# A change to a kernel

A Trainium2 kernel in Tile for eight cores. Each change is traced through the code before it is run; then its result is given, and at the end why.

## The inputs

From the reference program:

~~~python
kernel_name = 'mk_adj_resnorm_d1_adj_1024_871dae'
_drawn_inputs = setup_float32
def setup_float32(seed: int = 0):
    np.random.seed(seed)
    _w = jnp.asarray
    def _rec_inputs():
        import jax
        import jax.numpy as jnp
        _gk = jax.random.key(0)
        x = -0.0002928 + 1 * jax.random.normal(jax.random.fold_in(_gk, 1), (4096, 1024), jnp.float32)
        _a = jax.random.bernoulli(jax.random.fold_in(_gk, 2), 0.00195312, (4096, 4096))
        _af = _a.astype(jnp.float32)
        adj = _af
        return x, adj
    x, adj = _rec_inputs()
    def _L0_gnn_setup():
        import jax, jax.numpy as jnp
        import numpy as np
        N = 4096
        D_IN = 1024
        H = 16
        DH = D_IN // H
        ALPHA = 0.2
        MASK_VAL = -65500.0
        key = jax.random.key(0)
        ks = jax.random.split(key, 7)
        x = jax.random.normal(ks[0], (N, D_IN), dtype=jnp.float32)
        adj = jax.random.randint(ks[1], (N, N), 0, 2).astype(jnp.float32)
        s = 1.0 / np.sqrt(D_IN)
        W_seq = jax.random.normal(ks[2], (D_IN, D_IN), dtype=jnp.float32) * s
        a1 = jax.random.normal(ks[3], (DH,), dtype=jnp.float32) / np.sqrt(DH)
        a2 = jax.random.normal(ks[4], (DH,), dtype=jnp.float32) / np.sqrt(DH)
        W_out = jax.random.normal(ks[5], (D_IN, D_IN), dtype=jnp.float32) * s
        b_out = jax.random.normal(ks[6], (D_IN,), dtype=jnp.float32) * 0.01
        return {'x': x, 'adj': adj, 'W_seq': W_seq, 'a1': a1, 'a2': a2, 'W_out': W_out, 'b_out': b_out}
    _L0_gnn_all = _L0_gnn_setup()
    _L0_gnn_in = {k: v for k, v in _L0_gnn_all.items() if k in ('W_seq', 'a1', 'a2', 'W_out', 'b_out', )}
    del _L0_gnn_all
    return {
        "x": x,
        "adj": adj,
        "L0_gnn_W_seq": _L0_gnn_in["W_seq"],
        "L0_gnn_a1": _L0_gnn_in["a1"],
        "L0_gnn_a2": _L0_gnn_in["a2"],
        "L0_gnn_W_out": _L0_gnn_in["W_out"],
        "L0_gnn_b_out": _L0_gnn_in["b_out"],
    }
def setup_float32(seed=0):
    import zlib
    import numpy as np
    out = dict(_drawn_inputs(seed))
    spreads = {}
    factors = {'L0_gnn_b_out': 6.668}
    for name, (base, spread) in spreads.items():
        noise = np.random.default_rng([zlib.crc32(name.encode()), seed]).standard_normal(out[name].shape)
        drawn = base * np.exp(spread * noise) if base else spread * noise
        out[name] = jnp.asarray(drawn.astype(out[name].dtype))
    for name, factor in factors.items():
        out[name] = (out[name] * factor).astype(out[name].dtype)
    return out
def setup_inputs():
    return {k: jnp.asarray(v).astype(jnp.bfloat16) for k, v in setup_float32(0).items()}
~~~

## The kernel

This version passes the check below.

~~~python
from collections import deque
import concourse.bass as bass
from concourse import mybir
from concourse.masks import make_identity
from concourse.replica_groups import get_cc_xor_peer_info
ALU = mybir.AluOpType
ACTF = mybir.ActivationFunctionType
AX = mybir.AxisListType
BF = mybir.dt.bfloat16
F32 = mybir.dt.float32
F16 = mybir.dt.float16
U32 = mybir.dt.uint32
U16 = mybir.dt.uint16
N, D, H, DH = 4096, 1024, 16, 64
RT = 4
ET = 9
K = 32
F = D + 2 * H
ALPHA = 0.2
GROUPS = [list(range(8))]
def input_shard_spec():
    r = ("core_a", "core_b", "hbm")
    return {"x": (r, None), "adj": (r, None)}
def _rank0_route(arm):
    rank = arm.logical % 8
    peer = get_cc_xor_peer_info(arm.logical, rank, node_id_4=arm.node_id_4)
    route = dict(pid=peer.peer_pid, routing_id=peer.peer_routing_id, dma_engine_mask=peer.peer_dma_mask)
    return rank, route
def _arrivals_at_rank0():
    return sum(bin(get_cc_xor_peer_info(r, r, node_id_4=0).peer_dma_mask).count("1") for r in range(8))
def kernel(tc, ins, outs):
    nc = tc.nc
    x, adj = ins["x"], ins["adj"]
    w_seq, w_out = ins["L0_gnn_W_seq"], ins["L0_gnn_W_out"]
    a1, a2, b_out = ins["L0_gnn_a1"], ins["L0_gnn_a2"], ins["L0_gnn_b_out"]
    out = outs[0]
    table = nc.dram_tensor("seq_table", [8, 512, F], U16)
    table_rows = table[:, :, :].flatten().rearrange("(a b) -> a b", b=F)
    lands = [nc.dram_tensor(f"land{t}", [8, 128, D], BF) for t in range(RT)]
    on0 = nc.sync.partition_id() == 0
    ET_ = mybir.EngineType
    ordered = {ET_.PE, ET_.Activation, ET_.DVE, ET_.Pool}
    with (
        tc.sbuf_pool(name="const", bufs=1) as cp,
        tc.sbuf_pool(name="work", bufs=1) as wp,
        tc.psum_pool(name="big", bufs=3) as pb,
        tc.psum_pool(name="small", bufs=2) as ps,
        tc.manual_schedule(engines=ordered),
    ):
        nc.scalar.preload_act_table_set("natural_log_exp_and_others")
        xt = [cp.tile([128, D], BF, name=f"x{t}") for t in range(RT)]
        wseq = wp.tile([128, 8, D], BF, name="wseq", tag="b16", bufs=2)
        WT = wp.tile([128, 8, 8, 128], BF, name="WT", tag="b16", bufs=2)
        ad = [wp.tile([128, N], BF, name=f"ad{t}", tag="b8", bufs=10) for t in range(RT)]
        wv = w_seq[:, :].rearrange("(k p) n -> p k n", p=128)
        def load_x(t):
            nc.sync.dma_start(out=xt[t][:], in_=x[t * 128:(t + 1) * 128, :])
        def load_adj(t):
            nc.sync.dma_start(out=ad[t][:], in_=adj[t * 128:(t + 1) * 128, :])
        acol = cp.tile([128, 2], BF, name="acol")
        load_adj(0)
        load_x(0)
        for q in range(4):
            nc.sync.dma_start(out=wseq[:, 2 * q:2 * q + 2, :], in_=wv[:, 2 * q:2 * q + 2, :])
            if q == 0:
                for i, av in enumerate((a1, a2)):
                    for hh in range(2):
                        nc.sync.dma_start(out=acol[hh * DH:(hh + 1) * DH, i:i + 1], in_=av[:].unsqueeze(1))
        for t in range(1, RT):
            load_x(t)
        for t in range(1, RT):
            load_adj(t)
        bo = cp.tile([2, D], BF, name="bo")
        nc.vector.memset(bo[:], 1.0)
        nc.scalar.dma_start(out=bo[0:1, :], in_=b_out[:].unsqueeze(0))
        ident = cp.tile([128, 128], BF, name="ident")
        make_identity(nc, ident[:])
        ablk = cp.tile([128, 2, 2], BF, name="ablk")
        nc.vector.memset(ablk[:], 0.0)
        seg_iota = cp.tile([128, 256], BF, name="seg_iota")
        nc.gpsimd.iota(seg_iota[:], [[1, 256]], base=1, channel_multiplier=0, allow_small_or_imprecise_dtypes=True)
        seg_base = cp.tile([128, 16, 8], F32, name="seg_base")
        nc.gpsimd.iota(seg_base[:], [[256, 16], [0, 8]], base=0, channel_multiplier=0, allow_small_or_imprecise_dtypes=True)
        upper = cp.tile([128, 128], BF, name="upper")
        nc.gpsimd.memset(upper[:], 1.0)
        nc.gpsimd.affine_select(out=upper[:], in_=upper[:], compare_op=ALU.is_gt, fill=0.0, base=0, pattern=[[1, 128]], channel_multiplier=-1)
        iota_e = cp.tile([128, ET * 128], F16, name="iota_e")
        nc.gpsimd.iota(iota_e[:], [[1, ET * 128]], base=0, channel_multiplier=0, allow_small_or_imprecise_dtypes=True)
        iota_k = cp.tile([128, K], F32, name="iota_k")
        nc.gpsimd.iota(iota_k[:], [[1, K]], base=0, channel_multiplier=0, allow_small_or_imprecise_dtypes=True)
        epos = cp.tile([128, ET], F32, name="epos")
        nc.gpsimd.iota(epos[:], [[128, ET]], base=0, channel_multiplier=1, allow_small_or_imprecise_dtypes=True)
        ones_r = cp.tile([2, 128], BF, name="ones_r")
        nc.vector.memset(ones_r[:], 1.0)
        ones32 = cp.tile([32, 128], F32, name="ones32")
        nc.vector.memset(ones32[:], 1.0)
        identf = cp.tile([128, 128], F32, name="identf")
        nc.vector.tensor_copy(identf[:], ident[:])
        V = cp.tile([128, RT, K + 1 + H], F32, name="V")
        mine = cp.tile([128, RT, F], U16, name="mine")
        s2v = mine[:, :, D:F].bitcast(F32)
        s2own = cp.tile([128, RT, H], F32, name="s2own")
        s2all = cp.tile([128, 8, RT, H], F32, name="s2all")
        wa = cp.tile([128, 8, 2, 8, 2], BF, name="wa")
        wout = wp.tile([128, 8, D], BF, name="wout", tag="b16", bufs=2)
        xT = [None] * RT
        def x_transpose(t):
            pt = ps.tile([128, 8, 128], BF, name="sm")
            for k in range(8):
                nc.tensor.transpose(pt[:, k, :], xt[t][:, k * 128:(k + 1) * 128], ident[:])
            xT[t] = wp.tile([128, 8, 128], BF, name=f"xT{t}")
            nc.scalar.copy(xT[t][:], pt[:])
        def fold_scores(fill):
            pwa = ps.tile([128, 8, 8, 2, 2], F32, name="sm")
            for g in range(4):
                pt = pb.tile([128, 2, 8, 128], BF, name="mm")
                for kk in range(2):
                    for c in range(8):
                        nc.tensor.transpose(pt[:, kk, c, :], wseq[:, 2 * g + kk, c * 128:(c + 1) * 128], ident[:])
                nc.scalar.copy(WT[:, 2 * g, :, :], pt[:, 0, :, :])
                nc.scalar.copy(WT[:, 2 * g + 1, :, :], pt[:, 1, :, :])
                if g:
                    fold_mm(pwa, g - 1)
            project_seq(0)
            fold_mm(pwa, 3)
            for q in range(2):
                nc.vector.tensor_copy(wa[:, :, q, :, :], pwa[:, :, :, q, :])
        def fold_mm(pwa, g):
            for k in (2 * g, 2 * g + 1):
                for c in range(8):
                    nc.tensor.matmul(pwa[:, k, c, :, :].rearrange("p a b -> p (a b)"), WT[:, k, c, :], ablk[:].rearrange("p a b -> p (a b)"), start=True, stop=True)
        def project_seq(t):
            sq = pb.tile([128, D], F32, name="mm")
            for k in range(8):
                for hf in range(2):
                    nc.tensor.matmul(sq[:, hf * 512:(hf + 1) * 512], xT[t][:, k, :], wseq[:, k, hf * 512:(hf + 1) * 512], start=(k == 0), stop=(k == 7))
            dst = mine[:, t, 0:D].bitcast(BF)
            nc.scalar.copy(dst.rearrange("p (d h) -> p h d", h=H), sq[:].rearrange("p (h d) -> p h d", h=H))
        def project_scores(t):
            sp = ps.tile([128, 2, H], F32, name="sm")
            for k in range(8):
                nc.tensor.matmul(sp[:].rearrange("p a b -> p (a b)"), xT[t][:, k, :], wa[:, k, :, :, :].rearrange("p q c b -> p (q c b)"), start=(k == 0), stop=(k == 7))
            nc.scalar.copy(s2v[:, t, :], sp[:, 1, :])
            nc.scalar.copy(s2own[:, t, :], sp[:, 1, :])
            nc.scalar.copy(V[:, t, K + 1:], sp[:, 0, :])
        st = [dict() for _ in range(RT)]
        s1e = [cp.tile([128, ET, H], F32, name=f"s1e{t}") for t in range(RT)]
        jidx = [cp.tile([128, ET], U32, name=f"ji{t}") for t in range(RT)]
        onehot = [cp.tile([128, ET, 128], BF, name=f"oh{t}") for t in range(RT)]
        def encode(t, eng, lo=0, hi=16):
            e3 = ad[t][:].rearrange("p (s c) -> p s c", s=16)[:, lo:hi, :]
            eng.tensor_tensor(e3, e3, seg_iota[:].unsqueeze(1).to_broadcast([128, hi - lo, 256]), ALU.mult)
        def segment(t, s):
            if s == 0:
                st[t]["sl"] = wp.tile([128, 16, 8], F32, name="sl", bufs=2)
            nc.vector.max(st[t]["sl"][:, s, :], ad[t][:, s * 256:(s + 1) * 256])
        def slots(t):
            sl = st[t]["sl"]
            mk = wp.tile([128, 16, 8], F32, name="mk", bufs=2)
            deg = wp.tile([128, 1], F32, name="deg", bufs=2)
            degb = wp.tile([128, 1], BF, name="degb", bufs=2)
            half = wp.tile([128, 1], F32, name="half", bufs=2)
            nc.vector.tensor_scalar(mk[:], sl[:], 0.0, None, ALU.is_gt)
            yield 1
            nc.vector.tensor_reduce(deg[:], mk[:].rearrange("p a b -> p (a b)"), AX.X, ALU.add)
            nc.vector.tensor_tensor(mk[:], mk[:], seg_base[:], ALU.mult)
            nc.vector.tensor_copy(degb[:], deg[:])
            nc.vector.tensor_tensor(sl[:], sl[:], mk[:], ALU.add)
            nc.vector.tensor_scalar(half[:], deg[:], 0.5, -0.5, ALU.mult, ALU.add)
            st[t].update(degb=degb, half=half)
            yield 1
            cur = sl[:].rearrange("p a b -> p (a b)")
            for r in range(K // 8):
                nc.vector.max(V[:, t, 8 * r:8 * r + 8], cur)
                yield 1
                if r < K // 8 - 1:
                    nx = wp.tile([128, 128], F32, name="nx", bufs=2)
                    nc.vector.match_replace(nx[:], V[:, t, 8 * r:8 * r + 8], cur, 0.0)
                    cur = nx[:]
                    yield 1
        def ranges(t):
            half = st[t]["half"]
            po = ps.tile([128, 512], F32, name="sm")
            nc.tensor.matmul(po[:, 0:1], upper[:], st[t]["degb"][:], start=True, stop=True)
            yield 1
            nmid = wp.tile([128, 1], F32, name="nmid", bufs=2)
            nc.vector.scalar_tensor_tensor(nmid[:], po[:, 0:1], -1.0, half[:], ALU.mult, ALU.subtract)
            nc.vector.tensor_copy(V[:, t, K:K + 1], po[:, 0:1])
            dist = wp.tile([128, ET * 128], F16, name="dist", bufs=2)
            nc.scalar.activation(dist[:], iota_e[:], ACTF.Abs, bias=nmid[:])
            vh = wp.tile([128, 2, K + 1 + H], BF, name="vh", bufs=2)
            yield 1
            nc.vector.tensor_copy(vh[:, 0, :], V[:, t, :])
            yield 1
            nc.vector.tensor_tensor(vh[:, 1, :], V[:, t, :], vh[:, 0, :], ALU.subtract)
            yield 3
            OT = wp.tile([128, ET, 128], BF, name="OT", bufs=2)
            nc.vector.tensor_scalar(OT[:].rearrange("p a b -> p (a b)"), dist[:], half[:], None, ALU.is_le)
            st[t].update(OT=OT, vh=vh)
        def spread(t):
            OT, vh = st[t]["OT"], st[t]["vh"]
            ev = ps.tile([128, ET, K + 1 + H], F32, name="sm")
            for e in range(ET):
                for q in range(2):
                    nc.tensor.matmul(ev[:, e, :], OT[:, e, :], vh[:, q, :], start=(q == 0), stop=(q == 1))
            pt = pb.tile([128, 2048], BF, name="mm")
            for e in range(ET):
                nc.tensor.transpose(pt[:, e * 128:(e + 1) * 128], OT[:, e, :], ident[:])
            nc.scalar.copy(s1e[t][:], ev[:, :, K + 1:])
            nc.scalar.copy(onehot[t][:].rearrange("p a b -> p (a b)"), pt[:, 0:ET * 128])
            st[t]["ev"] = ev
            yield 5
        def pick(t):
            ev = st[t]["ev"]
            ke = wp.tile([128, ET], F32, name="ke", bufs=2)
            nc.vector.tensor_tensor(ke[:], epos[:], ev[:, :, K], ALU.subtract)
            yield 1
            sel = wp.tile([128, ET, K], F32, name="sel", bufs=2)
            nc.vector.tensor_tensor(sel[:], iota_k[:].unsqueeze(1).to_broadcast([128, ET, K]), ke[:].unsqueeze(2).to_broadcast([128, ET, K]), ALU.is_equal)
            yield 1
            nc.vector.tensor_tensor(sel[:], sel[:], ev[:, :, 0:K], ALU.mult)
            yield 1
            jf = wp.tile([128, ET], F32, name="jf", bufs=2)
            nc.vector.tensor_reduce(jf[:], sel[:], AX.X, ALU.add)
            yield 1
            nc.vector.tensor_scalar(jidx[t][:], jf[:], 1.0, 0.0, ALU.subtract, ALU.max)
        mbc = cp.tile([128, 2 * H], F32, name="mbc")
        def score_range():
            mm2 = wp.tile([128, 2, H], F32, name="mm2")
            s2r = s2all[:].rearrange("p r t h -> p h (r t)")
            nc.vector.tensor_reduce(mm2[:, 1, :], s2r, AX.X, ALU.min)
            nc.vector.tensor_reduce(mm2[:, 0, :], s2r, AX.X, ALU.max)
            nc.vector.tensor_scalar(mm2[:, 1, :], mm2[:, 1, :], -1.0, None, ALU.mult)
            pm = ps.tile([32, 128], F32, name="sm")
            nc.tensor.transpose(pm[:], mm2[:].rearrange("p a b -> p (a b)"), identf[:])
            yield 3
            mx = wp.tile([32, 1], F32, name="mx")
            nc.vector.tensor_reduce(mx[:], pm[:], AX.X, ALU.max)
            yield 1
            dg = wp.tile([32, 32], F32, name="dg")
            nc.vector.tensor_scalar(dg[:], identf[0:32, 0:32], mx[:], None, ALU.mult)
            pm2 = ps.tile([128, 32], F32, name="sm")
            nc.tensor.matmul(pm2[:], ones32[:], dg[:], start=True, stop=True)
            yield 3
            nc.vector.tensor_copy(mbc[:], pm2[:])
        CH = 3
        def gathers(t):
            gs = []
            for c in range(ET // CH):
                G = wp.tile([128, CH, F], U16, name="G", tag="b8", bufs=10)
                for q in range(CH):
                    e = CH * c + q
                    nc.gpsimd.indirect_dma_start(G[:, q, :], None, table_rows, bass.IndirectOffsetOnAxis(ap=jidx[t][:, e:e + 1], axis=0), bounds_check=N - 1, oob_is_err=False)
                gs.append(G)
            st[t]["gs"] = gs
        def weigh(t):
            u = wp.tile([128, ET, H], F32, name="u", bufs=2)
            lm = wp.tile([128, ET, H], F32, name="lm", bufs=2)
            nc.vector.tensor_tensor(lm[:], s1e[t][:], mbc[:, 0:H].unsqueeze(1).to_broadcast([128, ET, H]), ALU.add)
            nc.vector.scalar_tensor_tensor(lm[:], lm[:], ALPHA, lm[:], ALU.mult, ALU.max)
            w = wp.tile([128, ET, H], BF, name="w", bufs=3)
            for c, G in enumerate(st[t]["gs"]):
                sl = slice(CH * c, CH * c + CH)
                nc.vector.tensor_tensor(u[:, sl, :], G[:, :, D:F].bitcast(F32), s1e[t][:, sl, :], ALU.add)
            nc.vector.scalar_tensor_tensor(u[:], u[:], ALPHA, u[:], ALU.mult, ALU.max)
            nc.vector.tensor_tensor(u[:], u[:], lm[:], ALU.subtract)
            nc.scalar.activation(w[:], u[:], ACTF.Exp)
            st[t]["w"] = w
        def attend(t, c):
            if c == 0:
                st[t]["acc"] = pb.tile([128, D], F32, name="mm")
                st[t]["den"] = ps.tile([128, H], F32, name="sm")
            acc, den, w, G = st[t]["acc"], st[t]["den"], st[t]["w"], st[t]["gs"][c]
            for q in range(CH):
                e = CH * c + q
                gv = G[:, q, 0:D].bitcast(BF).rearrange("p (d h) -> p d h", h=H)
                nc.vector.tensor_tensor(gv, gv, w[:, e, :].unsqueeze(1).to_broadcast([128, DH, H]), ALU.mult)
                for hf in range(2):
                    nc.tensor.matmul(acc[:, hf * 512:(hf + 1) * 512], onehot[t][:, e, :], G[:, q, hf * 512:(hf + 1) * 512].bitcast(BF), start=(e == 0), stop=(e == ET - 1))
                nc.tensor.matmul(den[:], onehot[t][:, e, :], w[:, e, :], start=(e == 0), stop=(e == ET - 1))
        def normalize(t):
            rd = wp.tile([128, H], F32, name="rd", bufs=2)
            nc.vector.tensor_scalar(rd[:], st[t]["den"][:], 1e-30, None, ALU.max)
            nc.vector.reciprocal(rd[:], rd[:])
            hid = wp.tile([128, D], BF, name="hid", bufs=2)
            nc.vector.tensor_tensor(hid[:].rearrange("p (h d) -> p d h", h=H), st[t]["acc"][:].rearrange("p (d h) -> p d h", h=H), rd[:].unsqueeze(1).to_broadcast([128, DH, H]), ALU.mult)
            pt = ps.tile([128, 8, 128], BF, name="sm")
            for k in range(8):
                nc.tensor.transpose(pt[:, k, :], hid[:, k * 128:(k + 1) * 128], ident[:])
            hT = wp.tile([128, 8, 128], BF, name="hT", bufs=2)
            nc.scalar.copy(hT[:], pt[:])
            st[t]["hT"] = hT
        def outproj(t):
            hT = st[t]["hT"]
            po = pb.tile([128, D], F32, name="mm")
            for k in range(8):
                for hf in range(2):
                    nc.tensor.matmul(po[:, hf * 512:(hf + 1) * 512], hT[:, k, :], wout[:, k, hf * 512:(hf + 1) * 512], start=(k == 0), stop=False)
            for hf in range(2):
                nc.tensor.matmul(po[:, hf * 512:(hf + 1) * 512], ones_r[:], bo[:, hf * 512:(hf + 1) * 512], start=False, stop=True)
            neg = wp.tile([128, D], F32, name="neg")
            nc.scalar.activation(neg[:], po[:], ACTF.Relu, scale=-1.0, bias=1.0)
            ex = wp.tile([128, D], BF, name="ex", bufs=2)
            nc.scalar.activation(ex[:], neg[:], ACTF.Exp, scale=-1.0)
            st[t].update(po=po, ex=ex)
        def residual(t):
            po, ex = st[t]["po"], st[t]["ex"]
            y = wp.tile([128, D], BF, name="y", bufs=2)
            nc.vector.tensor_tensor(y[:], po[:], ex[:], ALU.max)
            sm = wp.tile([128, 4], F32, name="sm4", bufs=2)
            nc.vector.scalar_tensor_tensor(y[:], y[:], 1.0, xt[t][:], ALU.mult, ALU.add, accum_out=sm[:, 0:1])
            nc.vector.tensor_scalar(sm[:, 1:2], sm[:, 0:1], -1.0 / D, None, ALU.mult)
            nc.scalar.activation(ex[:], y[:], ACTF.Square, bias=sm[:, 1:2], accum_out=sm[:, 2:3])
            st[t].update(y=y, sm4=sm)
        def layernorm(t):
            y, sm = st[t]["y"], st[t]["sm4"]
            nc.vector.tensor_scalar(sm[:, 2:3], sm[:, 2:3], 1.0 / D, 1e-5, ALU.mult, ALU.add)
            nc.scalar.activation(sm[:, 2:3], sm[:, 2:3], ACTF.Ln)
            nc.scalar.activation(sm[:, 3:4], sm[:, 2:3], ACTF.Exp, scale=-0.5)
            o = wp.tile([128, D], BF, name="o", bufs=2)
            nc.vector.tensor_scalar(o[:], y[:], sm[:, 1:2], sm[:, 3:4], ALU.add, ALU.mult)
            st[t]["o"] = o
        with tc.collective(replica_groups=GROUPS, shared_outs=[table[:, :, :], s2all[:]], sems=RT + 1) as cc:
            def send(t):
                return cc.remote_dma_broadcast_einops(table[:, t * 128:(t + 1) * 128, :], mine[:, t, :], remote_sem=cc.sems[t], repeat="R p f -> S R p f")
            fillers = deque()
            def fill(n):
                for _ in range(n):
                    if fillers:
                        fillers.popleft()()
            def run(*stages):
                for stage in stages:
                    for n in stage:
                        fill(n)
            def queue_tile(t, enc):
                if enc:
                    for lo in range(0, 16, 4):
                        fillers.append(lambda lo=lo: encode(t, nc.vector, lo, lo + 4))
                for q in range(16):
                    fillers.append(lambda q=q: segment(t, q))
            def project(t):
                project_seq(t)
                project_scores(t)
            x_transpose(0)
            queue_tile(0, True)
            fill(4)
            for hh in range(2):
                nc.vector.tensor_copy(ablk[hh * DH:(hh + 1) * DH, :, hh], acol[hh * DH:(hh + 1) * DH, :])
            fill(99)
            run(slots(0))
            fold_scores(fill)
            queue_tile(1, True)
            project_scores(0)
            inc = send(0)
            encode(2, nc.gpsimd, 0, 8)
            for t in range(1, RT):
                x_transpose(t)
            project(1)
            send(1)
            encode(2, nc.gpsimd, 8, 16)
            project(2)
            send(2)
            encode(3, nc.gpsimd, 0, 8)
            project(3)
            inc2 = cc.remote_dma_broadcast_einops(s2all[:].rearrange("p r t h -> p r (t h)"), s2own[:].rearrange("p t h -> p (t h)"), remote_sem=cc.sems[RT], repeat="R p f -> S p R f")
            send(3)
            encode(3, nc.gpsimd, 8, 16)
            fill(99)
            queue_tile(2, False)
            run(slots(1), ranges(0), spread(0), pick(0))
            fill(99)
            queue_tile(3, False)
            run(slots(2), ranges(1), spread(1), pick(1))
            fill(99)
            cc.wait_inc(cc.sems[RT], inc2, acquire=[s2all[:]])
            rng = score_range()
            fillers.extend([lambda: next(rng, None)] * 4)
            run(slots(3), ranges(2), spread(2), pick(2))
            fill(99)
            run(ranges(3), spread(3), pick(3))
            for t in range(RT):
                cc.wait_inc(cc.sems[t], inc, acquire=[table[:, t * 128:(t + 1) * 128, :]])
        arrivals = _arrivals_at_rank0()
        out_v = out[:, :].rearrange("(r t p) f -> t r p f", t=RT, p=128)
        gathers(0)
        gathers(1)
        nc.gpsimd.dma_start(out=wout[:], in_=w_out[:, :].rearrange("(k p) n -> p k n", p=128))
        with tc.collective(replica_groups=GROUPS, shared_outs=[l[:, :, :] for l in lands], sems=RT) as cc:
            def ship(t):
                for arm in tc.SwitchCoreId([mybir.EngineType.Pool], n=128):
                    _, route = _rank0_route(arm)
                    cc.remote_dma(lands[t][arm.logical % 8, :, :], st[t]["o"][:], remote_sem=cc.sems[t], **route)
            def store(t):
                for arm in tc.SwitchCoreId([mybir.EngineType.Pool], n=128):
                    if arm.logical % 8 == 0:
                        cc.wait_inc(cc.sems[t], arrivals, acquire=[lands[t][:, :, :]])
                nc.sync.dma_start(out=out_v[t], in_=lands[t][:, :, :], cond=on0, cond_hint=True)
            weigh(0)
            for c in range(3):
                attend(0, c)
            gathers(2)
            weigh(1)
            for t in range(RT + 1):
                if t + 1 < RT:
                    attend(t + 1, 0)
                if t < RT:
                    normalize(t)
                for c in (1, 2):
                    if t + 1 < RT:
                        attend(t + 1, c)
                if t == 0:
                    gathers(3)
                if t + 2 < RT:
                    weigh(t + 2)
                if t:
                    residual(t - 1)
                    layernorm(t - 1)
                    if t > 1:
                        store(t - 2)
                    ship(t - 1)
                if t < RT:
                    outproj(t)
            store(RT - 1)
~~~

## The check

Each version is built for the chip and then run in the instruction-level simulator with its race detector on. The run must end, and the outputs must be finite and agree with the reference within bounds. A version can fail by a data race, a semaphore race, a deadlock, NaN or inf, wrong values, a read of memory that it has not written, or a refusal by the build. The simulator fills memory that was never written with NaN and refuses most reads of bytes that still belong to an earlier tile. Tile gives a tile its slot at its first write; tiles of one tag take their slots in the order in which the code first writes them, while other ready work may be reordered; a deadlock over slots is found when the kernel is built. The race detector takes semaphore waits and drains, with what follows from them, as order. Queue order serves between TensorE's matmuls and transposes, except in the row-tile case below; on another engine it does not order a compute instruction's write after an earlier compute instruction's read, whatever the distance. It also counts as data races, when nothing orders them, two engines on one PSUM bank and 32-partition quadrant, reads included; two matmuls from different row tiles of one tiling mode into one bank and quadrant; and two Pool instructions in which different Q7 cores both read or both write the same 16 partitions, the cores being counted from each operand's start partition. A wait on an engine's compute instruction covers its earlier compute instructions. Most reads of SBUF or PSUM bytes last written under another tensor's name are refused, padding included.

## Change 1, to the kernel above

~~~diff
--- before.py
+++ after.py
@@ -27,7 +27,7 @@
     route = dict(pid=peer.peer_pid, routing_id=peer.peer_routing_id, dma_engine_mask=peer.peer_dma_mask)
     return rank, route
 def _arrivals_at_rank0():
-    return sum(bin(get_cc_xor_peer_info(r, r, node_id_4=0).peer_dma_mask).count("1") for r in range(8))
+    return sum(bin(get_cc_xor_peer_info(r, r, node_id_4=0).peer_dma_mask).count("1") for r in range(1, 8))
 def kernel(tc, ins, outs):
     nc = tc.nc
     x, adj = ins["x"], ins["adj"]
@@ -123,6 +123,7 @@
                     fold_mm(pwa, g - 1)
             project_seq(0)
             fold_mm(pwa, 3)
+            fill(4)
             for q in range(2):
                 nc.vector.tensor_copy(wa[:, :, q, :, :], pwa[:, :, :, q, :])
         def fold_mm(pwa, g):
@@ -174,7 +175,7 @@
                 nc.vector.max(V[:, t, 8 * r:8 * r + 8], cur)
                 yield 1
                 if r < K // 8 - 1:
-                    nx = wp.tile([128, 128], F32, name="nx", bufs=2)
+                    nx = wp.tile([128, 128], F32, name="nx", bufs=4)
                     nc.vector.match_replace(nx[:], V[:, t, 8 * r:8 * r + 8], cur, 0.0)
                     cur = nx[:]
                     yield 1
@@ -266,18 +267,17 @@
             nc.vector.tensor_tensor(u[:], u[:], lm[:], ALU.subtract)
             nc.scalar.activation(w[:], u[:], ACTF.Exp)
             st[t]["w"] = w
-        def attend(t, c):
-            if c == 0:
+        def attend(t, e):
+            if e == 0:
                 st[t]["acc"] = pb.tile([128, D], F32, name="mm")
                 st[t]["den"] = ps.tile([128, H], F32, name="sm")
-            acc, den, w, G = st[t]["acc"], st[t]["den"], st[t]["w"], st[t]["gs"][c]
-            for q in range(CH):
-                e = CH * c + q
-                gv = G[:, q, 0:D].bitcast(BF).rearrange("p (d h) -> p d h", h=H)
-                nc.vector.tensor_tensor(gv, gv, w[:, e, :].unsqueeze(1).to_broadcast([128, DH, H]), ALU.mult)
-                for hf in range(2):
-                    nc.tensor.matmul(acc[:, hf * 512:(hf + 1) * 512], onehot[t][:, e, :], G[:, q, hf * 512:(hf + 1) * 512].bitcast(BF), start=(e == 0), stop=(e == ET - 1))
-                nc.tensor.matmul(den[:], onehot[t][:, e, :], w[:, e, :], start=(e == 0), stop=(e == ET - 1))
+            acc, den, w, G = st[t]["acc"], st[t]["den"], st[t]["w"], st[t]["gs"][e // CH]
+            q = e % CH
+            gv = G[:, q, 0:D].bitcast(BF).rearrange("p (d h) -> p d h", h=H)
+            nc.vector.tensor_tensor(gv, gv, w[:, e, :].unsqueeze(1).to_broadcast([128, DH, H]), ALU.mult)
+            for hf in range(2):
+                nc.tensor.matmul(acc[:, hf * 512:(hf + 1) * 512], onehot[t][:, e, :], G[:, q, hf * 512:(hf + 1) * 512].bitcast(BF), start=(e == 0), stop=(e == ET - 1))
+            nc.tensor.matmul(den[:], onehot[t][:, e, :], w[:, e, :], start=(e == 0), stop=(e == ET - 1))
         def normalize(t):
             rd = wp.tile([128, H], F32, name="rd", bufs=2)
             nc.vector.tensor_scalar(rd[:], st[t]["den"][:], 1e-30, None, ALU.max)
@@ -290,34 +290,42 @@
             hT = wp.tile([128, 8, 128], BF, name="hT", bufs=2)
             nc.scalar.copy(hT[:], pt[:])
             st[t]["hT"] = hT
-        def outproj(t):
+        def outproj(t, parts):
             hT = st[t]["hT"]
             po = pb.tile([128, D], F32, name="mm")
-            for k in range(8):
-                for hf in range(2):
-                    nc.tensor.matmul(po[:, hf * 512:(hf + 1) * 512], hT[:, k, :], wout[:, k, hf * 512:(hf + 1) * 512], start=(k == 0), stop=False)
-            for hf in range(2):
-                nc.tensor.matmul(po[:, hf * 512:(hf + 1) * 512], ones_r[:], bo[:, hf * 512:(hf + 1) * 512], start=False, stop=True)
             neg = wp.tile([128, D], F32, name="neg")
-            nc.scalar.activation(neg[:], po[:], ACTF.Relu, scale=-1.0, bias=1.0)
             ex = wp.tile([128, D], BF, name="ex", bufs=2)
-            nc.scalar.activation(ex[:], neg[:], ACTF.Exp, scale=-1.0)
+            for p in range(parts):
+                for k in range(8):
+                    for hf in range(2)[p * 2 // parts:(p + 1) * 2 // parts]:
+                        nc.tensor.matmul(po[:, hf * 512:(hf + 1) * 512], hT[:, k, :], wout[:, k, hf * 512:(hf + 1) * 512], start=(k == 0), stop=False)
+                for hf in range(2)[p * 2 // parts:(p + 1) * 2 // parts]:
+                    nc.tensor.matmul(po[:, hf * 512:(hf + 1) * 512], ones_r[:], bo[:, hf * 512:(hf + 1) * 512], start=False, stop=True)
+                sl = slice(p * D // parts, (p + 1) * D // parts)
+                nc.scalar.activation(neg[:, sl], po[:, sl], ACTF.Relu, scale=-1.0, bias=1.0)
+                nc.scalar.activation(ex[:, sl], neg[:, sl], ACTF.Exp, scale=-1.0)
             st[t].update(po=po, ex=ex)
-        def residual(t):
+        def residual(t, parts=1):
             po, ex = st[t]["po"], st[t]["ex"]
             y = wp.tile([128, D], BF, name="y", bufs=2)
-            nc.vector.tensor_tensor(y[:], po[:], ex[:], ALU.max)
-            sm = wp.tile([128, 4], F32, name="sm4", bufs=2)
-            nc.vector.scalar_tensor_tensor(y[:], y[:], 1.0, xt[t][:], ALU.mult, ALU.add, accum_out=sm[:, 0:1])
-            nc.vector.tensor_scalar(sm[:, 1:2], sm[:, 0:1], -1.0 / D, None, ALU.mult)
+            sm = wp.tile([128, 6], F32, name="sm6", bufs=2)
+            for p in range(parts):
+                sl = slice(p * D // parts, (p + 1) * D // parts)
+                nc.vector.tensor_tensor(y[:, sl], po[:, sl], ex[:, sl], ALU.max)
+                nc.vector.scalar_tensor_tensor(y[:, sl], y[:, sl], 1.0, xt[t][:, sl], ALU.mult, ALU.add, accum_out=sm[:, 4 + p:5 + p])
+            if parts == 2:
+                nc.vector.tensor_tensor(sm[:, 4:5], sm[:, 4:5], sm[:, 5:6], ALU.add)
+            nc.vector.tensor_scalar(sm[:, 1:2], sm[:, 4:5], -1.0 / D, None, ALU.mult)
             nc.scalar.activation(ex[:], y[:], ACTF.Square, bias=sm[:, 1:2], accum_out=sm[:, 2:3])
-            st[t].update(y=y, sm4=sm)
-        def layernorm(t):
-            y, sm = st[t]["y"], st[t]["sm4"]
+            st[t].update(y=y, sm=sm)
+        def variance(t):
+            sm = st[t]["sm"]
             nc.vector.tensor_scalar(sm[:, 2:3], sm[:, 2:3], 1.0 / D, 1e-5, ALU.mult, ALU.add)
             nc.scalar.activation(sm[:, 2:3], sm[:, 2:3], ACTF.Ln)
             nc.scalar.activation(sm[:, 3:4], sm[:, 2:3], ACTF.Exp, scale=-0.5)
-            o = wp.tile([128, D], BF, name="o", bufs=2)
+        def scale(t):
+            y, sm = st[t]["y"], st[t]["sm"]
+            o = wp.tile([128, D], BF, name="o", bufs=3)
             nc.vector.tensor_scalar(o[:], y[:], sm[:, 1:2], sm[:, 3:4], ALU.add, ALU.mult)
             st[t]["o"] = o
         with tc.collective(replica_groups=GROUPS, shared_outs=[table[:, :, :], s2all[:]], sems=RT + 1) as cc:
@@ -348,8 +356,8 @@
                 nc.vector.tensor_copy(ablk[hh * DH:(hh + 1) * DH, :, hh], acol[hh * DH:(hh + 1) * DH, :])
             fill(99)
             run(slots(0))
+            queue_tile(1, True)
             fold_scores(fill)
-            queue_tile(1, True)
             project_scores(0)
             inc = send(0)
             encode(2, nc.gpsimd, 0, 8)
@@ -370,14 +378,18 @@
             run(slots(1), ranges(0), spread(0), pick(0))
             fill(99)
             queue_tile(3, False)
-            run(slots(2), ranges(1), spread(1), pick(1))
+            run(ranges(1), spread(1), pick(1))
             fill(99)
             cc.wait_inc(cc.sems[RT], inc2, acquire=[s2all[:]])
             rng = score_range()
             fillers.extend([lambda: next(rng, None)] * 4)
-            run(slots(3), ranges(2), spread(2), pick(2))
+            both = [slots(2), slots(3)]
+            while both:
+                for stage in list(both):
+                    if next(stage, None) is None:
+                        both.remove(stage)
+                    fill(1)
             fill(99)
-            run(ranges(3), spread(3), pick(3))
             for t in range(RT):
                 cc.wait_inc(cc.sems[t], inc, acquire=[table[:, t * 128:(t + 1) * 128, :]])
         arrivals = _arrivals_at_rank0()
@@ -385,39 +397,53 @@
         gathers(0)
         gathers(1)
         nc.gpsimd.dma_start(out=wout[:], in_=w_out[:, :].rearrange("(k p) n -> p k n", p=128))
+        weigh(0)
+        fillers.extend([lambda e=e: attend(0, e) for e in range(ET)])
+        run(ranges(2), spread(2), pick(2))
+        gathers(2)
+        run(ranges(3), spread(3), pick(3))
+        fill(99)
+        weigh(1)
         with tc.collective(replica_groups=GROUPS, shared_outs=[l[:, :, :] for l in lands], sems=RT) as cc:
             def ship(t):
+                o = st[t]["o"]
                 for arm in tc.SwitchCoreId([mybir.EngineType.Pool], n=128):
-                    _, route = _rank0_route(arm)
-                    cc.remote_dma(lands[t][arm.logical % 8, :, :], st[t]["o"][:], remote_sem=cc.sems[t], **route)
+                    rank, route = _rank0_route(arm)
+                    if rank:
+                        cc.remote_dma(lands[t][rank, :, :], o[:], remote_sem=cc.sems[t], **route)
+                    elif t == 0:
+                        cc.wait_entry_barrier(synchronizes=[lands[t][:, :, :]])
+                nc.sync.dma_start(out=out_v[t][0], in_=o[:], cond=on0, cond_hint=True)
             def store(t):
                 for arm in tc.SwitchCoreId([mybir.EngineType.Pool], n=128):
                     if arm.logical % 8 == 0:
                         cc.wait_inc(cc.sems[t], arrivals, acquire=[lands[t][:, :, :]])
-                nc.sync.dma_start(out=out_v[t], in_=lands[t][:, :, :], cond=on0, cond_hint=True)
-            weigh(0)
-            for c in range(3):
-                attend(0, c)
-            gathers(2)
-            weigh(1)
+                nc.sync.dma_start(out=out_v[t][1:8], in_=lands[t][1:8, :, :], cond=on0, cond_hint=True)
             for t in range(RT + 1):
-                if t + 1 < RT:
-                    attend(t + 1, 0)
+                def edges(lo, hi):
+                    if t + 1 < RT:
+                        for e in range(lo, hi):
+                            attend(t + 1, e)
+                edges(0, 2)
                 if t < RT:
                     normalize(t)
-                for c in (1, 2):
-                    if t + 1 < RT:
-                        attend(t + 1, c)
+                edges(2, 3)
+                if t:
+                    residual(t - 1, 2 if t == RT else 1)
                 if t == 0:
                     gathers(3)
-                if t + 2 < RT:
-                    weigh(t + 2)
+                edges(3, 5)
                 if t:
-                    residual(t - 1)
-                    layernorm(t - 1)
+                    variance(t - 1)
+                if t < RT:
+                    outproj(t, 2 if t == RT - 1 else 1)
+                edges(5, 7)
+                if t:
+                    scale(t - 1)
                     if t > 1:
                         store(t - 2)
                     ship(t - 1)
-                if t < RT:
-                    outproj(t)
+                edges(7, 9)
+                if t + 2 < RT:
+                    weigh(t + 2)
             store(RT - 1)
~~~

### Trace

1. Hunks in order.
 - `_arrivals_at_rank0`: sums ranks 1 to 7.
 - `fold_scores`: `fill(4)` added before the `wa` copies.
 - `slots`: tag `nx` goes from 2 to 4 bufs.
 - `attend(t, e)`: one edge per call (`acc` in `mm`, `den` in `sm`).
 - `outproj(t, parts)`, `residual(t, parts)`: column halves; `sm4` becomes `sm6` with six columns.
 - `layernorm`: split into `variance` and `scale`; `o` has 3 bufs.
 - `queue_tile(1, True)`: moved before `fold_scores`.
 - `slots(2)` and `slots(3)`: run interleaved; `ranges/spread/pick` of 2 and 3 move after `gathers(1)`, with `attend(0, e)` as fillers.
 - `ship`/`store`: rank 0 sends nothing to itself; its `o` goes to `out_v[t][0]`, and `lands[t][1:8]` to `out_v[t][1:8]`.
 - Main loop: reordered.

2. Arrivals. Rank 0's arm no longer reaches `cc.remote_dma`, so `cc.sems[t]` on rank 0 receives only from ranks 1 to 7, and `range(1, 8)` drops exactly rank 0's popcount. `rank = arm.logical % 8` is the row written in `lands[t]`. The wait and the increments agree.

3. Early filler. After `run(slots(0))` the queue is empty, since `fill(99)` came first. `queue_tile(1, True)` puts 4 encodes and 16 segments in it, and `fill(4)` pops the four encodes of `ad[1]`. Could these DVE instructions block `wa`? They need `seg_iota` and the load of `ad[1]`, a sync DMA that does not wait on `wa`. The 16 segments go at the later `fill(99)`, before `queue_tile(2, False)`. No cycle.

4. Interleaved slots. Does every 2-buf tag survive? `sl(2)` takes the place of `sl(0)`, and `sl(3)` is first written after `slots(1)` ended. `half(2)`, `degb(2)` follow `ranges(0)`; `half(3)`, `degb(3)` follow `ranges(1)`, now run before the loop. Tiles 2 and 3 then hold both slots until `ranges(2)` and `ranges(3)`. `nx` is written a0, b0, a1, b1, a2, b2 in four slots: a2 takes a0's slot, whose last reader is the `match_replace` that made a1, earlier on DVE. The loop tests `next(stage, None) is None`; the yields are 1, so a stage leaves only at its end. The four `rng` calls cover three yields plus the tail that writes `mbc`, and finish well before `weigh(0)`.

5. PSUM slots with `den(0)` alive across tiles 2 and 3. `sm` has two one-bank slots: its largest tile is 2048 bytes, and `ev` takes 9 * 49 * 4 = 1764. Order: `po(2)`, then `fill(1)` runs `attend(0, 0)`, making `den(0)`. `nmid` and the `V` copy release `po(2)`. `ev(2)` takes that slot until `pick(2)`, then `po(3)`, `ev(3)` in turn. Would a strict rotation put `po(3)` on `den(0)`? The earlier kernel wrote `den(0)`, `den(1)`, `pt`, `den(2)` with `den(1)` still live; rotation would have locked that, so a free slot is taken. `den(1)` comes only after `pick(3)`. This closes.

6. `mm` has 3 slots of two banks, the other six banks. `acc(0)` plus the `pt` of `spread(2)`, then of `spread(3)`: two. Loop t=0: `acc(0)`, `acc(1)`; `normalize(0)` frees `acc(0)`; then `po(0)`. t=1: `acc(1)`, `po(0)`, `acc(2)` make three; `normalize(1)` frees `acc(1)`, `residual(0)` frees `po(0)`, and only then does `outproj(1)` allocate. t=2 is alike with `acc(3)`. t=3: `acc(3)`, `po(2)`, both freed before `po(3)`. No fourth tile is needed.

7. Fillers of tile 0. `ranges(2)` yields 1+1+1+3 = 6, running edges 0 to 5; `spread(2)` yields 5 and runs 6 to 8. `e // CH`, `e % CH` give chunk and row, so `start` at 0 and `stop` at 8 stay right. `den`'s bank receives only `den`, and each half of `acc` is its own bank.

8. Gather slots. `b8` has 10. The four `ad` are dead after their segments; G(0), G(1), G(2) make 9. `gathers(3)` follows all of `attend(0)`, so three are free again. `gathers(2)` follows `pick(2)` and `gathers(3)` follows `pick(3)`; `jidx` is written first. `weigh(2)` ends t=0, before `attend(2, 0)`; `w(3)` at t=1 reuses `w(0)` of 3 bufs. Fine.

9. Halved `outproj(3, 2)`. `range(2)[0:1]` then `[1:2]`; part p uses bank hf=p only, columns 512p to 512p+512. PE writes bank 1 while ACT reads bank 0: different banks, which the Trainium skill's PSUM page measures as clean. Can DVE's `tensor_tensor(y[:, sl], po[:, sl], ex[:, sl])` meet ACT on one bank? It needs that half's Exp, which follows that half's Relu, the last ACT read of the bank. `Square` overwrites `ex` after reading all of `y`, hence after both halves were consumed.

10. `sm6`. Column 4 is written for part 0 and column 5 for part 1; the add of columns 4 and 5 runs only for two parts. One part reads only column 4. Columns 1, 2, 3 are written before `variance` and `scale` read them; column 0 is never read. Values match the old sum.

11. Space. Const pool: xt 8192, mine 8448, onehot 9216, the rest 13728, total 39584. Work: `b16` 32768, `b8` 81920, `xT` 8192, `sl` and `mk` 2048, `nx` 2048, `dist` and `OT` 9216, `sel` 2304, `u` and `lm` 2304, `w` 864, `hid`, `hT`, `neg`, `ex`, `y` 20480, `o` 6144, the small ones 1440 (`deg`, `degb`, `half` 192, `nmid` 64, `vh` 448, `ke` and `jf` 256, `mm2`, `mx`, `dg` 288, `rd` 128, `sm6` 64). Sum 169728. Together 209312 bytes. The SBUF page of the Trainium skill gives about 208 KiB usable; about 3,500 bytes remain. It fits, narrowly.

12. Ship and store. Is row 0 of `lands` read unwritten? `store` reads `lands[t][1:8]`, rows the seven senders fill, after the `wait_inc`. Row 0 of the output comes from `o` by a sync DMA with `cond=on0`; Tile orders it after `scale`'s write and holds `o`'s slot for it. Both views are [128, 1024] and [7, 128, 1024], on disjoint output rows. Rank 0 drops its only remote DMAs of the second collective, and with them any wait for peers' entry there; `elif t == 0: cc.wait_entry_barrier(...)` restores one. The builder's treatment of that call is not printed. Senders start with `ship(0)` at t=1 on every rank, and rank 0's `store(0)` sits at t=2, so no circular wait appears.

13. Main loop operand order: `residual(t-1)` follows the previous trip's `outproj`, `variance` precedes `scale`, and `ship(t-1)` follows `scale(t-1)`. At t=4 `residual(3, 2)` pairs with `outproj(3, 2)`. The last `store(3)` follows `ship(3)`. No name is read before it is set.

14. Weighing. No certain fault appears. The riskiest new access is `den(0)` holding an `sm` slot through two tiles; the release of each `po` and `ev` in DVE program order closes it. What remains is the unseen barrier call in an arm without remote DMAs and the roughly 3,500 spare bytes. The forecast is a pass.

Verdict before the run: it passes the check (chance of passing: 82 in 100).

### Result

The version passed the check.

## Why change 1 passed

A near version deadlocked:

~~~text
concourse.bass_interp.DeadlockException: Deadlock detected!
Tile nx_787 (needed by I-788, InstMatchReplace from kernel.py::179) is waiting for a slot of tag 'nx' (without tag= or offset=, a tile's tag is its name) of pool 'work' (bufs=2); all of that tag's slots are held by nx_781, nx_783.
If the tiles on a line above must be live at the same time, raise bufs= for their tag or give some of them another tag.
Core 0, ins I-790, InstMatchReplace from kernel.py::179 deadlocked waiting for instruction I-788, InstMatchReplace from kernel.py::179 to start in instruction I-790
[cut]
~~~

From that version to this one:

~~~diff
--- before.py
+++ after.py
@@ -176,5 +176,5 @@
                 yield 1
                 if r < K // 8 - 1:
-                    nx = wp.tile([128, 128], F32, name="nx", bufs=2)
+                    nx = wp.tile([128, 128], F32, name="nx", bufs=4)
                     nc.vector.match_replace(nx[:], V[:, t, 8 * r:8 * r + 8], cur, 0.0)
                     cur = nx[:]
@@ -379,5 +379,5 @@
             fill(99)
             queue_tile(3, False)
-            run(slots(2), ranges(1), spread(1), pick(1))
+            run(ranges(1), spread(1), pick(1))
             fill(99)
             cc.wait_inc(cc.sems[RT], inc2, acquire=[s2all[:]])
@@ -412,4 +412,6 @@
                     if rank:
                         cc.remote_dma(lands[t][rank, :, :], o[:], remote_sem=cc.sems[t], **route)
+                    elif t == 0:
+                        cc.wait_entry_barrier(synchronizes=[lands[t][:, :, :]])
                 nc.sync.dma_start(out=out_v[t][0], in_=o[:], cond=on0, cond_hint=True)
             def store(t):
~~~

The riskiest spot is the loop over `both = [slots(2), slots(3)]`. Each generator makes three `nx` tiles (`if r < K // 8 - 1` with K = 32). Its `match_replace` reads the old one through `cur` while it writes the next. Call them a0, a1, a2 for one tile and b0, b1, b2 for the other.

In alternation a0 and b0 are both live when a1 is first written. a0 is released only after a1's `match_replace` has read it, and b0 is still needed for b1. Three slots are therefore needed at once. `bufs=4` gives a1 a free slot, and a2 comes after a0's last reader.

The near version differs here by `bufs=2`. Of its other differing lines, the earlier `run(slots(2), ...)` runs one chain alone, and the barrier line makes no `nx` tile. Its message says that `nx_787` waits for a slot while `nx_781` and `nx_783` hold both. Those two are likely a0 and b0, and `nx_787` likely a1; I-790 then waits behind I-788.

The rule, from the message and the code: a tile keeps its slot until its last access, here a read, so a chain that reads its old tile while writing the next needs one slot more than the number of chains running. In the kernel before the change each `slots(t)` ran by itself in `run`, with at most two `nx` tiles live, so `bufs=2` was enough.

On a chip. No chip run of this version is shown, and a pass in the simulator leaves that open.

The trace in hindsight. The forecast was right. Step 4 decided it: a2 takes a0's slot, "whose last reader is the `match_replace` that made a1". It did not say that two slots would fail. One step is partly false.

Step 5: "rotation would have locked that". In the old loop `den(2)` would only have waited for `normalize(1)` to read `den(1)`, and that DVE read depends on nothing that follows `den(2)` on TensorE. The step's result still holds: Tile takes slots from a free pool.

The sums of step 11 recount correctly: 39584, 169728 and 209312, with about 3,500 bytes left. The pass shows that the tiles fit and that the barrier call, which step 12 left as unprinted behaviour, builds and runs.

To carry over. When generators that used to run one after another are interleaved, count the tiles of each shared tag live at each first write; a chain that reads its old tile while writing the next needs a slot beyond one per chain.
